# A change to a kernel

A Trainium2 kernel in raw Bass. Each change is traced through the code before it is run; then its result is given, and at the end why.

## The inputs

From the reference program:

~~~python
kernel_name = 'mk_vit_tower_d1_tok_img768_r4_ecd18a'
~~~

The reference program's inputs, by name, type and shape:

~~~text
x: float32 [2, 32, 128, 128]
L0_tok_conv_w: float32 [128, 32, 8, 8]
L0_tok_conv_b: float32 [128]
L0_tok_ln1_g: float32 [2, 128]
L0_tok_ln1_b: float32 [2, 128]
L0_tok_qkv_w: float32 [2, 128, 1536]
L0_tok_out_w: float32 [2, 512, 128]
L0_tok_out_b: float32 [2, 128]
L0_tok_ln2_g: float32 [2, 128]
L0_tok_ln2_b: float32 [2, 128]
L0_tok_ff1_w: float32 [2, 128, 512]
L0_tok_ff1_b: float32 [2, 512]
L0_tok_ff2_w: float32 [2, 512, 128]
L0_tok_ff2_b: float32 [2, 128]
L0_tok_lnf_g: float32 [128]
L0_tok_lnf_b: float32 [128]
L0_tok_head_w: float32 [128, 192]
L0_tok_head_b: float32 [192]
L0_attn_W_qkv: float32 [192, 576]
L0_attn_W_out: float32 [192, 192]
L0_attn_b_out: float32 [192]
L0_ffn_w_fc: float32 [768, 192]
L0_ffn_b_fc: float32 [768]
L0_ffn_w_proj: float32 [192, 768]
L0_ffn_b_proj: float32 [192]
L0_ffn_alpha_e: float32 [3]
L0_ffn_alpha_r: float32 [3]
~~~

## The kernel

This version passes the check below. Parts that the changes do not touch are left out, as marked.

~~~python
from contextlib import ExitStack
import numpy as np
import concourse.bass as bass
from concourse import mybir
F32 = mybir.dt.float32
F32R = mybir.dt.float32r
ALU = mybir.AluOpType
ACT = mybir.ActivationFunctionType
AX_X = mybir.AxisListType.X
P = 128
IMAGES, LAYERS = 2, 2
CHANNELS, SIDE, PATCH = 32, 128, 8
TOKENS = (SIDE // PATCH) ** 2
TILES = TOKENS // P
D = 128
KCONV = CHANNELS * PATCH * PATCH // P
HEADS, DH = 8, 64
INNER = HEADS * DH
PAIRS = INNER // P
FF = 512
FC = FF // P
E = 192
EC = 96
ECH = E // EC
H3, D3 = 12, 16
HMAX = 768
# ... lines 27 to 29 left out
SEG = 48
HSEG, ESEG = HMAX // SEG, E // SEG
EPS_LN, EPS_Z = 1e-5, 1e-6
STEPS = IMAGES * LAYERS
COL = {}
# ... lines 35 to 44 left out
def build(nc, small, embed0, patches1, qkv_w, rest_w, rows, mix, fc_w, proj_w, head_w, aqkv_w, aout_w, out):
    with ExitStack() as ctx:
# ... lines 47 to 50 left out
        def sems(name):
            return [sem(f"{name}{i}") for i in range(IMAGES)]
# ... lines 53 to 59 left out
        def col(name, n=0, parts=P):
            at = P + EC + COL[name][0] + n
            return small_sb[0:parts, at:at + 1]
# ... lines 63 to 65 left out
        qkvw = [sb("qkvw0", [P, 3 * INNER]), spare[:, 0:3 * INNER]]
        aqkvw = spare[0:EC, 3 * INNER:3 * INNER + ECH * 3 * E].rearrange("p (c n) -> p c n", c=ECH)
# ... lines 68 to 71 left out
        qkvw_parts = [parts(f"qkvw{l}", [P, 3 * INNER]) for l in range(LAYERS)]
        ff1w_parts = [parts(f"ff1w{l}", [P, FF]) for l in range(LAYERS)]
        aqkvw_parts = parts("aqkvw", [EC, ECH, 3 * E])
        fcw_parts = parts("fcw", [EC, ECH, HMAX])
# ... lines 76 to 91 left out
        fcw = fcw_raw
# ... lines 93 to 97 left out
        def ff1w_all(l):
            return restw[l][:, PAIRS * D:PAIRS * D + FF]
        def ff2w(l, c):
            at = PAIRS * D + FF + c * D
# ... lines 102 to 112 left out
        yT = per_image("yT", [P, TOKENS])
        yT_hi, yT_lo = (list(z) for z in zip(*(parts(f"yT{i}", [P, TOKENS]) for i in range(IMAGES))))
# ... lines 115 to 119 left out
        ktok = shared("ktok", [P, TILES, INNER])
        vtok = shared("vtok", [P, TILES, INNER])
        nqmax = per_image("nqmax", [P, TILES, HEADS])
# ... lines 123 to 144 left out
        bank = [ctx.enter_context(nc.psum_tensor(f"bank{i}", [P, 512], F32)) for i in range(8)]
        KB, QB, VB = bank[0:2], bank[2:4], bank[4:6]
        SB_, CB = bank[6], bank[7]
        loaded = {n: sem(f"loaded_{n}") for n in (
            ["small", "mix", "rows", "fc", "proj", "head", "aqkv", "aout", "patches1a", "patches1b"]
            + [f"embed{j}" for j in range(CONV_PIECES)]
            + [f"qkv{l}" for l in range(LAYERS)] + [f"rest{l}" for l in range(LAYERS)])}
# ... lines 152 to 155 left out
        mix_copied = sem("mix_copied")
        split_hi, split_lo = ({n: sem(f"{n}_{part}") for n in ("qkv0", "qkv1", "ff1_0", "ff1_1", "aqkv", "fc")}
                              for part in ("hi", "lo"))
        fc_mixed = sem("fc_mixed")
        mixed_weights = sem("mixed_weights")
        conv_done, embT_ready, emb_turned, x_ready = (sems(n) for n in ("conv_done", "embT_ready", "emb_turned", "x_ready"))
# ... lines 162 to 169 stand in the diff
        q_turned, qT_ready, ctx_done, ctxbd_ready, cw_done, rksum_ready, cw_ready, att_done = (
            sems(n) for n in ("q_turned", "qT_ready", "ctx_done", "ctxbd_ready", "cw_done", "rksum_ready",
                              "cw_ready", "att_done"))
        x_mid, ff1_done, hid_ready, ff2_done, x_new = (
            sems(n) for n in ("x_mid", "ff1_done", "hid_ready", "ff2_done", "x_new"))
        h_ready, hb_ready, h2_ready, outs_ready, stored = (
            sems(n) for n in ("h_ready", "hb_ready", "h2_ready", "outs_ready", "stored"))
        head_done, qk3_done, v3_done, qk3m_ready, qk3e_ready, qk3_ready, v3_ready = (
            sem(n) for n in ("head_done", "qk3_done", "v3_done", "qk3m_ready", "qk3e_ready", "qk3_ready", "v3_ready"))
        kv3_done, kv3_ready, ksum3_ready, qks3_ready, den3_sum, den3_ready, z3_ready, qz3_ready = (
            sem(n) for n in ("kv3_done", "kv3_ready", "ksum3_ready", "qks3_ready", "den3_sum", "den3_ready",
# ... lines 181 to 184 left out
        def LN1(l):
            return 2 * l
        def LN2(l):
            return 2 * l + 1
        LNF, LN3, LN4 = 2 * LAYERS, 2 * LAYERS + 1, 2 * LAYERS + 2
        block = ctx.enter_context(nc.Block())
        @block.sync
        def _(sp):
            sp.dma_start(small_sb[:], small).then_inc(loaded["small"], 16)
            per = KCONV // CONV_PIECES
            half = KCONV // 2
            for j in range(CONV_PIECES):
                sp.dma_start(embed_sb[:, j * per:(j + 1) * per, :],
                             embed0[:, j * per:(j + 1) * per, :]).then_inc(loaded[f"embed{j}"], 16)
                if j == 0:
                    sp.dma_start(mix_sb[:], mix).then_inc(loaded["mix"], 16)
            sp.dma_start(patches1_sb[:, 0:half, :], patches1[:, 0:half, :]).then_inc(loaded["patches1a"], 16)
            sp.dma_start(qkvw[0][:], qkv_w[0]).then_inc(loaded["qkv0"], 16)
            sp.dma_start(patches1_sb[:, half:, :], patches1[:, half:, :]).then_inc(loaded["patches1b"], 16)
            sp.dma_start(restw[0][:], rest_w[0]).then_inc(loaded["rest0"], 16)
            sp.dma_start(rows_sb[:], rows.to_broadcast([P, NROW])).then_inc(loaded["rows"], 16)
            sp.dma_start(projw_raw[:], proj_w).then_inc(loaded["proj"], 16)
            sp.dma_start(restw[1][:], rest_w[1]).then_inc(loaded["rest1"], 16)
            sp.dma_start(headw[:], head_w).then_inc(loaded["head"], 16)
            sp.dma_start(aoutw[:], aout_w).then_inc(loaded["aout"], 16)
            sp.wait_ge(conv_done[0], 1)
            sp.wait_ge(conv_done[1], 1)
            sp.dma_start(qkvw[1], qkv_w[1]).then_inc(loaded["qkv1"], 16)
            sp.dma_start(aqkvw, aqkv_w).then_inc(loaded["aqkv"], 16)
            sp.dma_start(fcw_raw, fc_w).then_inc(loaded["fc"], 16)
# ... lines 215 to 220 left out
        def _(pe):
# ... lines 222 to 231 left out
            def conv(i, dst, first=0, last=KCONV):
                for c in range(first, last):
                    if i == 0 and c % (KCONV // CONV_PIECES) == 0:
                        pe.wait_ge(loaded[f"embed{c // (KCONV // CONV_PIECES)}"], 16)
                    if i == 1 and c % (KCONV // 2) == 0:
                        pe.wait_ge(loaded["patches1a" if c == 0 else "patches1b"], 16)
# ... lines 238 to 247 left out
            def turn_norm(i, n, dst):
                pe.wait_ge(xn_ready[i], n + 1)
                for t in range(TILES):
                    if n <= LNF:
                        mm = nc.tensor.transpose(dst[:, t * P:(t + 1) * P], xn[i][:, t, 0:D], ident)
                    else:
                        for c in range(ECH):
                            at = c * TOKENS + t * P
                            mm = nc.tensor.transpose(dst[0:EC, at:at + P], xn[i][:, t, c * EC:(c + 1) * EC], ident)
                mm.then_inc(turned[i], 1)
            def qkv_k(l, i):
                pe.wait_ge(split_lo[f"qkv{l}"], 1)
                pe.wait_ge(yT_hi_ready[i], LN1(l) + 1)
                pe.wait_ge(yT_lo_ready[i], LN1(l) + 1)
                for b in range(2):
                    for c in range(2):
                        at = INNER + (2 * b + c) * P
# ... lines 265 to 267 left out
                    mm.then_inc(k_done[i], 1)
            def qkv_q(l, i):
                pe.wait_ge(split_lo[f"qkv{l}"], 2)
                for t in range(TILES):
                    weight_right(QB[t][:], lambda part, n: (yT_hi, yT_lo)[part][i][:, t * P:(t + 1) * P],
                                 lambda part, n: qkvw_parts[l][part][:, 0:INNER]).then_inc(q_done[i], 1)
            def qkv_v(l, i):
# ... lines 275 to 277 left out
                for t in range(TILES):
                    weight_right(VB[t][:], lambda part, n: (yT_hi, yT_lo)[part][i][:, t * P:(t + 1) * P],
                                 lambda part, n: qkvw_parts[l][part][:, 2 * INNER:3 * INNER]).then_inc(v_done[i], 1)
            def turn_k(l, i):
                pe.wait_ge(kexp_ready[i], PAIRS * (l + 1))
                for t in range(TILES):
                    for c in range(PAIRS):
                        mm = nc.tensor.transpose(KB[t][:, c * P:(c + 1) * P], kexp[i][:, c, t * P:(t + 1) * P], ident)
# ... lines 286 to 292 stand in the diff
                                              ktok[i][:, t, p * P:(p + 1) * P], start=(t == 0), stop=(t == TILES - 1))
                mm.then_inc(ctx_done[i], 1)
            def context_out(l, i):
                pe.wait_ge(loaded[f"rest{l}"], 16)
                pe.wait_ge(ctxbd_ready[i], 2 * (l + 1))
                for p in range(PAIRS):
                    mm = nc.tensor.matmul(VB[1][:, p * D:(p + 1) * D], ctxbd[i][:, p, :], outw(l, p),
                                          start=True, stop=True)
                mm.then_inc(cw_done[i], 1)
            def turn_q(l, i):
                for t in range(TILES):
                    pe.wait_ge(qn_ready[i], TILES * l + t + 1)
                    for c in range(PAIRS):
                        mm = nc.tensor.transpose(QB[t][:, c * P:(c + 1) * P], qn[i][:, t, c * P:(c + 1) * P], ident)
                    mm.then_inc(q_turned[i], 1)
            def attend(l, i, t):
                if t == 0:
                    pe.wait_ge(cw_ready[i], l + 1)
                pe.wait_ge(qT_ready[i], TILES * l + t + 1)
                for c in range(PAIRS):
                    mm = nc.tensor.matmul(VB[0][:, t * D:(t + 1) * D], qT[i][:, t, c * P:(c + 1) * P],
                                          cw[i][:, c, :], start=(c == 0), stop=(c == PAIRS - 1))
                if t == TILES - 1:
                    mm.then_inc(att_done[i], 1)
            def ff1(l, i):
                pe.wait_ge(split_lo[f"ff1_{l}"], 1)
                pe.wait_ge(yT_hi_ready[i], LN2(l) + 1)
                pe.wait_ge(yT_lo_ready[i], LN2(l) + 1)
# ... lines 321 to 327 left out
            def ff2(l, i):
                pe.wait_ge(hid_ready[i], FC * (l + 1))
                for t in range(TILES):
                    for c in range(FC):
                        mm = nc.tensor.matmul(SB_[:, t * D:(t + 1) * D], hid[i][:, c, t * P:(t + 1) * P],
                                              ff2w(l, c), start=(c == 0), stop=(c == FC - 1))
                mm.then_inc(ff2_done[i], 1)
            def mix_masks():
                pe.wait_ge(loaded["mix"], 16)
                pe.wait_ge(alpha_ready, 3)
                for c in range(ECH):
                    nc.tensor.matmul(SB_[0:EC, c * HSEG:(c + 1) * HSEG], alpha_mask_e[:, c * EC:(c + 1) * EC],
                                     mask_hseg, start=True, stop=True)
                for c in range(HC):
                    at = 64 + c * (ESEG + 1)
                    nc.tensor.matmul(SB_[:, at:at + ESEG + 1], mask_h[:, c * P:(c + 1) * P], alpha_eseg[:],
                                     start=True, stop=True)
                nc.tensor.matmul(SB_[:, 128:128 + E], alpha[:], mask_e, start=True, stop=True).then_inc(mix_psum, 1)
# ... lines 346 to 351 stand in the diff
                mm.then_inc(head_done, 1)
            def qkv3(i):
                pe.wait_ge(split_lo["aqkv"], 1)
                pe.wait_ge(yT_hi_ready[i], LN3)
                pe.wait_ge(yT_lo_ready[i], LN3)
                for t in range(TILES):
                    weight_right(QB[t][:, 0:2 * E],
                                 lambda part, c: (yT3_hi, yT3_lo)[part][i][:, c, t * P:(t + 1) * P],
                                 lambda part, c: aqkvw_parts[part][:, c, 0:2 * E], ECH).then_inc(qk3_done, 1)
                if i == 0:
                    pe.wait_ge(x_mid[1], LAYERS)
                else:
                    pe.wait_ge(h2_ready[0], 1)
                for t in range(TILES):
                    weight_right(VB[t][:, 0:E],
                                 lambda part, c: (yT3_hi, yT3_lo)[part][i][:, c, t * P:(t + 1) * P],
                                 lambda part, c: aqkvw_parts[part][:, c, 2 * E:3 * E], ECH).then_inc(v3_done, 1)
            def context3(i):
                pe.wait_ge(qk3_ready, TILES * i + TILES)
                for t in range(TILES):
                    mm = nc.tensor.matmul(KB[1][:, 0:E], ones[:], qk3[i][:, t, E:2 * E],
                                          start=(t == 0), stop=(t == TILES - 1))
                mm.then_inc(kv3_done, 1)
                pe.wait_ge(v3_ready, TILES * i + TILES)
                for c in range(ECH):
                    for t in range(TILES):
                        mm = nc.tensor.matmul(KB[0][0:EC, c * EC:(c + 1) * EC], v3[i][:, t, c * EC:(c + 1) * EC],
                                              qk3[i][:, t, E + c * EC:E + (c + 1) * EC],
                                              start=(t == 0), stop=(t == TILES - 1))
                mm.then_inc(kv3_done, 1)
            def context_out3(i):
                pe.wait_ge(loaded["aout"], 16)
                pe.wait_ge(kv3_ready, i + 1)
                for c in range(ECH):
                    mm = nc.tensor.matmul(VB[0][0:EC, c * E:(c + 1) * E], kv3[i][:, c, :], aoutw[:, c, :],
                                          start=True, stop=True)
                mm.then_inc(cw3_done, 1)
            def turn_q3(i):
                pe.wait_ge(qz3_ready, i + 1)
                for t in range(TILES):
                    for c in range(ECH):
                        at = c * TOKENS + t * P
# ... lines 394 to 403 left out
            def fc3(i, g):
                if g == 0:
                    pe.wait_ge(split_lo["fc"], ECH)
                    pe.wait_ge(yT_hi_ready[i], LN4)
                    pe.wait_ge(yT_lo_ready[i], LN4)
                if g == 2:
                    pe.wait_ge(hid3_ready, HC * i + 2)
                dst = (SB_, CB, SB_)[g]
                for j in range(2):
                    hc = 2 * g + j
                    mm = weight_left(dst[:, j * TOKENS:(j + 1) * TOKENS],
                                     lambda part, c: fcw_parts[part][:, c, hc * P:(hc + 1) * P],
                                     lambda part, c: (yT3_hi, yT3_lo)[part][i][:, c, :], ECH)
                mm.then_inc(fc_done, 1)
# ... lines 418 to 426 left out
            pe.wait_ge(loaded["small"], 16)
# ... lines 428 to 433 left out
            for s in range(STEPS):
                l, i = divmod(s, IMAGES)
                lp, ip = divmod(s - 1, IMAGES)
                if s == 0:
                    conv(1, QB[0], half, KCONV)
# ... lines 439 to 442 left out
                if s:
                    turn_norm(ip, LN2(lp), SB_)
                else:
                    embedding_to_tokens(1, CB)
                qkv_v(l, i)
                if s:
                    ff1(lp, ip)
                turn_k(l, i)
                context(l, i)
                if s:
                    ff2(lp, ip)
# ... lines 454 to 487 stand in the diff
                if g == 1:
                    pe.wait_ge(outs_ready[0], 1)
                fc3(1, g)
            proj3(1)
        @block.vector
        def _(dve):
            def norm_stats(i, n, src, width, ready, count):
                dve.wait_ge(ready, count)
                for t in range(TILES):
                    nc.vector.bn_stats(stats[i][:, t, :], src[:, t, 0:width]).then_inc(stats_done[i], 1)
                for t in range(TILES):
                    dve.wait_ge(stats_done[i], TILES * n + t + 1)
                    nc.vector.bn_aggr(mv[i][:, t, :], stats[i][:, t, :]).then_inc(mv_done[i], 1)
                dve.wait_ge(mv_done[i], TILES * (n + 1))
                nc.vector.tensor_scalar(var[i][:], mv[i][:, :, 1], EPS_LN, None, ALU.add).then_inc(var_ready[i], 1)
            def norm_apply(i, n, src, width):
                dve.wait_ge(rstd_ready[i], n + 1)
                for t in range(TILES):
# ... lines 506 to 520 stand in the diff
                nc.vector.tensor_copy(yT3_hi[i][:], src).then_inc(yT_hi_ready[i], 1)
                dve.wait_ge(yT_hi_ready[i], n)
                nc.vector.tensor_tensor(yT3_lo[i][:], src, yT3_hi[i][:].bitcast(F32),
                                        ALU.subtract).then_inc(yT_lo_ready[i], 1)
            def weight_low_part(name, n, raw, hi, lo):
                dve.wait_ge(split_hi[name], n)
                nc.vector.tensor_tensor(lo, raw, hi.bitcast(F32), ALU.subtract).then_inc(split_lo[name], 1)
            def x_from_embedding(i, bankof):
                dve.wait_ge(emb_turned[i], 1)
                nc.vector.tensor_copy(x[i][:].rearrange("p t d -> p (t d)"),
                                      bankof[:, 0:TILES * D]).then_inc(x_ready[i], 1)
            def k_max(l, i):
                for b in range(2):
                    dve.wait_ge(k_done[i], 2 * l + b + 1)
# ... lines 535 to 557 stand in the diff
                nc.vector.reciprocal(rksum[i][:], ksum[i][:]).then_inc(rksum_ready[i], 1)
            def context_scaled(l, i):
                dve.wait_ge(cw_done[i], l + 1)
                dve.wait_ge(rksum_ready[i], l + 1)
                nc.vector.scalar_tensor_tensor(out=cw[i][:], in0=VB[1][:].rearrange("p (c d) -> p c d", c=PAIRS),
                                               scalar=DH ** -0.5, in1=rksum[i][:].unsqueeze(2).to_broadcast([P, PAIRS, D]),
                                               op0=ALU.mult, op1=ALU.mult).then_inc(cw_ready[i], 1)
            def add_attention(l, i):
                dve.wait_ge(att_done[i], l + 1)
                dve.wait_ge(xb_ready[i], 2 * l + 1)
                nc.vector.tensor_tensor(x[i][:].rearrange("p t d -> p (t d)"), VB[0][:, 0:TILES * D],
                                        xb[i][:].rearrange("p t d -> p (t d)"), ALU.add).then_inc(x_mid[i], 1)
            def add_ff(l, i):
                dve.wait_ge(ff2_done[i], l + 1)
                dve.wait_ge(xb_ready[i], 2 * l + 2)
                nc.vector.tensor_tensor(x[i][:].rearrange("p t d -> p (t d)"), SB_[:, 0:TILES * D],
                                        xb[i][:].rearrange("p t d -> p (t d)"), ALU.add).then_inc(x_new[i], 1)
            def bias_row(name):
                return rows_sb[:, ROW[name]:ROW[name] + E].unsqueeze(1).to_broadcast([P, TILES, E])
            def h_from_head(i):
                dve.wait_ge(head_done, i + 1)
                dve.wait_ge(loaded["rows"], 16)
                nc.vector.tensor_tensor(h[i][:], KB[0][:, 0:TILES * E].rearrange("p (t e) -> p t e", t=TILES),
                                        bias_row("head_b"), ALU.add).then_inc(h_ready[i], 1)
            def phi3_min(i, t):
                dve.wait_ge(qk3_done, TILES * i + t + 1)
                nc.vector.tensor_scalar(qk3m[i][:, t, :], QB[t][:, 0:2 * E], 0.0, None,
                                        ALU.min).then_inc(qk3m_ready, 1)
            def phi3_sum(i, t):
                dve.wait_ge(qk3e_ready, TILES * i + t + 1)
                nc.vector.scalar_tensor_tensor(out=qk3[i][:, t, :], in0=QB[t][:, 0:2 * E], scalar=0.0,
                                               in1=qk3e[i][:, t, :], op0=ALU.max, op1=ALU.add).then_inc(qk3_ready, 1)
            def k3_sums(i):
                dve.wait_ge(kv3_done, 2 * i + 1)
                nc.vector.tensor_scalar(ksum3[i][:], KB[1][:, 0:E], 1.0, None, ALU.add).then_inc(ksum3_ready, 1)
# ... lines 593 to 597 left out
                nc.vector.tensor_reduce(den3[i][:],
                                        qks3[i].rearrange("p t (h d) -> p t h d", d=D3),
                                        AX_X, ALU.add).then_inc(den3_sum, 1)
                dve.wait_ge(den3_sum, i + 1)
                nc.vector.tensor_scalar(den3[i][:], den3[i][:], EPS_Z, None, ALU.add).then_inc(den3_ready, 1)
            def z3_apply(i):
                dve.wait_ge(den3_ready, i + 1)
                nc.vector.reciprocal(z3[i][:], den3[i][:]).then_inc(z3_ready, 1)
                dve.wait_ge(z3_ready, i + 1)
                nc.vector.tensor_tensor(qz3[i].rearrange("p t (h d) -> p t h d", d=D3), qk3_q(i),
                                        z3[i][:].unsqueeze(3).to_broadcast([P, TILES, H3, D3]), ALU.mult).then_inc(qz3_ready, 1)
            def qk3_q(i):
                return qk3[i][:, :, 0:E].rearrange("p t (h d) -> p t h d", d=D3)
            def kv3_masked(i):
                dve.wait_ge(kv3_done, 2 * i + 2)
                nc.vector.tensor_tensor(kv3[i][:], KB[0][0:EC, 0:ECH * EC].rearrange("p (c e) -> p c e", c=ECH),
                                        headmask.unsqueeze(1).to_broadcast([EC, ECH, EC]),
                                        ALU.mult).then_inc(kv3_ready, 1)
            def q3_to_sbuf(i):
                dve.wait_ge(qz3_turned, i + 1)
                nc.vector.tensor_copy(qzT3[i][:].rearrange("p c t -> p (c t)"),
                                      QB[0][0:EC, 0:ECH * TOKENS]).then_inc(qzT3_ready, 1)
# ... lines 620 to 624 left out
            def add_ff3(i):
                dve.wait_ge(proj_done, i + 1)
                dve.wait_ge(hb_ready[i], 2)
                nc.vector.tensor_tensor(outs[i][:].rearrange("p t e -> p (t e)"), CB[:, 0:TILES * E],
# ... lines 629 to 632 left out
            dve.wait_ge(loaded["mix"], 16)
# ... lines 634 to 637 left out
            nc.vector.tensor_scalar(alpha_eseg[:, ESEG:], ones[0:MIX, 0:1], alpha_e, alpha_r,
                                    ALU.mult, ALU.mult).then_inc(alpha_ready, 1)
            x_from_embedding(0, KB[1])
            norm_stats(0, LN1(0), x[0], D, x_ready[0], 1)
            for n, third in enumerate((1, 0, 2)):
                at = slice(third * INNER, (third + 1) * INNER)
# ... lines 644 to 649 stand in the diff
                if s:
                    add_attention(lp, ip)
                    norm_stats(ip, LN2(lp), x[ip], D, x_mid[ip], lp + 1)
# ... lines 653 to 713 stand in the diff
            norm_stats(1, LN4, h[1], E, h2_ready[1], 1)
            norm_apply(1, LN4, h[1], E)
            add_ff3(0)
            norm_out3(1, LN4, SB_)
            add_ff3(1)
        @block.scalar
        def _(act):
            def embedding_bias(i, bankof):
                act.wait_ge(conv_done[i], 1)
                nc.scalar.activation(embT[i][:], bankof[:, 0:TOKENS], ACT.Identity,
                                     bias=col("conv_b")).then_inc(embT_ready[i], 1)
            def copy_masks():
                act.wait_ge(mix_psum, 1)
                nc.scalar.activation(fc_mix[:].rearrange("p c s -> p (c s)"), SB_[0:EC, 0:ECH * HSEG],
                                     ACT.Copy).then_inc(mix_copied, 1)
                nc.scalar.activation(proj_mix[:].rearrange("p c s -> p (c s)"), SB_[:, 64:64 + HC * (ESEG + 1)],
                                     ACT.Copy).then_inc(mix_copied, 1)
                nc.scalar.activation(projb[:], SB_[:, 128:128 + E], ACT.Copy).then_inc(mix_copied, 1)
            def weight_high_part(name, raw, hi):
                nc.scalar.activation(hi, raw, ACT.Copy).then_inc(split_hi[name], 1)
            def k_exp(l, i):
                for c in range(PAIRS):
                    act.wait_ge(nkmax_ready[i], 2 * l + c // 2 + 1)
                    nc.scalar.activation(kexp[i][:, c, :], KB[c // 2][:, (c % 2) * TOKENS:(c % 2 + 1) * TOKENS],
                                         ACT.Exp, bias=nkmax[i][:, c:c + 1],
                                         accum_out=ksum[i][:, c:c + 1]).then_inc(kexp_ready[i], 1)
            def q_exp(l, i, t):
                act.wait_ge(qsub_ready[i], TILES * l + t + 1)
                nc.scalar.activation(q[i][:, t, :], q[i][:, t, :], ACT.Exp).then_inc(qexp_ready[i], 1)
# ... lines 743 to 748 stand in the diff
                for a in range(2):
                    src = VB[0][a * DH:(a + 1) * DH, :].rearrange("p (c d) -> p c d", c=PAIRS)
                    nc.scalar.activation(ctxbd[i][a * DH:(a + 1) * DH, :, a * DH:(a + 1) * DH],
                                         src[:, :, a * DH:(a + 1) * DH], ACT.Copy).then_inc(ctxbd_ready[i], 1)
            def q_to_sbuf(l, i, t):
                act.wait_ge(q_turned[i], TILES * l + t + 1)
                nc.scalar.activation(qT[i][:, t, :], QB[t][:], ACT.Copy).then_inc(qT_ready[i], 1)
            def gelu(l, i):
                for c in range(FC):
                    act.wait_ge(ff1_done[i], 2 * l + c // 2 + 1)
                    src = (SB_ if c < 2 else CB)
                    nc.scalar.activation(hid[i][:, c, :], src[:, (c % 2) * TOKENS:(c % 2 + 1) * TOKENS], ACT.Gelu,
                                         bias=col("ff1_b", l * FC + c)).then_inc(hid_ready[i], 1)
# ... lines 762 to 764 left out
            def v3_to_sbuf(i):
                for t in range(TILES):
                    act.wait_ge(v3_done, TILES * i + t + 1)
                    nc.scalar.activation(v3[i][:, t, :], VB[t][:, 0:E], ACT.Copy).then_inc(v3_ready, 1)
            def context3_to_sbuf(i):
                act.wait_ge(cw3_done, i + 1)
                nc.scalar.activation(cw3[i][:].rearrange("p c e -> p (c e)"), VB[0][0:EC, 0:ECH * E],
                                     ACT.Copy).then_inc(cw3_ready, 1)
            def gelu3(i, first, last):
                act.wait_ge(mixed_weights, 1)
                for hc in range(first, last):
                    act.wait_ge(fc_done, HC // 2 * i + hc // 2 + 1)
                    src = (SB_, CB, SB_)[hc // 2]
                    nc.scalar.activation(hid3[i][:, hc, :], src[:, (hc % 2) * TOKENS:(hc % 2 + 1) * TOKENS],
                                         ACT.Gelu_apprx_tanh, bias=fcb[:, hc:hc + 1]).then_inc(hid3_ready, 1)
            act.wait_ge(loaded["small"], 16)
            embedding_bias(0, KB[0])
            copy_masks()
            act.wait_ge(loaded["qkv0"], 16)
            for third in (1, 0, 2):
                at = slice(third * INNER, (third + 1) * INNER)
                weight_high_part("qkv0", qkvw[0][:, at], qkvw_parts[0][0][:, at])
            embedding_bias(1, QB[0])
            for s in range(STEPS):
# ... lines 789 to 815 stand in the diff
            gelu(1, 1)
            for t in range(TILES):
                phi3_exp(0, t)
            v3_to_sbuf(0)
            context3_to_sbuf(0)
# ... lines 821 to 828 stand in the diff
        def _(pool):
            def rsqrt(i, n):
                pool.wait_ge(var_ready[i], n + 1)
                nc.gpsimd.tensor_tensor(rstd[i][:], var[i][:], minus_half[:], ALU.pow).then_inc(rstd_ready[i], 1)
            def add_bias(i, name, l, ready, count):
                pool.wait_ge(loaded["rows"], 16)
                pool.wait_ge(ready, count)
                at = ROW[name] + l * D
                nc.gpsimd.tensor_tensor(xb[i][:], x[i][:], rows_sb[:, at:at + D].unsqueeze(1).to_broadcast([P, TILES, D]),
                                        ALU.add).then_inc(xb_ready[i], 1)
            def normalise_q(l, i, t):
                pool.wait_ge(rqsum_ready[i], TILES * l + t + 1)
                nc.gpsimd.tensor_tensor(qn[i][:, t, :].rearrange("p (h d) -> p h d", h=HEADS),
                                        q[i][:, t, :].rearrange("p (h d) -> p h d", h=HEADS),
                                        rqsum[i][:, t, :].unsqueeze(2).to_broadcast([P, HEADS, DH]),
# ... lines 844 to 848 left out
            def mix_biases():
                pool.wait_ge(mix_copied, 3)
                pool.wait_ge(loaded["rows"], 16)
# ... lines 852 to 855 left out
            def mix_fc():
                pool.wait_ge(loaded["fc"], 16)
                for c in range(ECH):
                    view = fcw[:, c, :].rearrange("p (s n) -> p s n", n=SEG)
                    last = nc.gpsimd.tensor_tensor(view, view, fc_mix[:, c, :].unsqueeze(2).to_broadcast([EC, HSEG, SEG]),
                                                   ALU.mult)
                last.then_inc(fc_mixed, 1)
            def mix_proj():
                pool.wait_ge(loaded["proj"], 16)
                for c in range(HC):
                    view = projw[:, c, :].rearrange("p (s n) -> p s n", n=SEG)
                    last = nc.gpsimd.tensor_tensor(view, view,
                                                   proj_mix[:, c, 0:ESEG].unsqueeze(2).to_broadcast([P, ESEG, SEG]),
                                                   ALU.mult)
                last.then_inc(mixed_weights, 1)
            def weight_low_part(name, n, raw, hi, lo):
                pool.wait_ge(split_hi[name], n)
                nc.gpsimd.tensor_tensor(lo, raw, hi.bitcast(F32), ALU.subtract).then_inc(split_lo[name], 1)
# ... lines 874 to 911 stand in the diff
            add_bias3(1, "b_out", rows_sb[:, ROW["b_out"]:ROW["b_out"] + E], h_ready[1])
            rsqrt(1, LN4)
            add_bias3(1, "b_proj", projb[:], h2_ready[1])
def _chunks(w, rows):
    return np.ascontiguousarray(w.reshape(w.shape[0] // rows, rows, w.shape[1]).transpose(1, 0, 2))
def kernel(**inputs):
# ... lines 918 to 920 left out
    T = "L0_tok_"
# ... lines 922 to 924 left out
    convT = a[T + "conv_w"].reshape(D, KCONV * P).T
# ... lines 926 to 936 left out
    rest = [np.concatenate([_chunks(a[T + "out_w"][l], P).reshape(P, -1), a[T + "ff1_w"][l],
# ... lines 938 to 958 left out
~~~

## The check

Each version is built for the chip and then run in the instruction-level simulator with its race detector on. The run must end, and the outputs must be finite and agree with the reference within bounds. A version can fail by a data race, a semaphore race, a deadlock, NaN or inf, wrong values, a read of memory that it has not written, or a refusal by the build. The simulator fills memory that was never written with NaN and refuses most reads of bytes that still belong to an earlier tile. The race detector takes semaphore waits and drains, with what follows from them, as order. Queue order serves between TensorE's matmuls and transposes, except in the row-tile case below; on another engine it does not order a compute instruction's write after an earlier compute instruction's read, whatever the distance. It also counts as data races, when nothing orders them, two engines on one PSUM bank and 32-partition quadrant, reads included; two matmuls from different row tiles of one tiling mode into one bank and quadrant; and two Pool instructions in which different Q7 cores both read or both write the same 16 partitions, the cores being counted from each operand's start partition. A wait on an engine's compute instruction covers its earlier compute instructions. Most reads of SBUF or PSUM bytes last written under another tensor's name are refused, padding included.

## Change 1, to the kernel above

~~~diff
--- before.py
+++ after.py
@@ -162,8 +162,9 @@
         stats_done, mv_done, var_ready, rstd_ready, xn_ready, turned, yT_ready, yT_hi_ready, yT_lo_ready = (
             sems(n) for n in ("stats_done", "mv_done", "var_ready", "rstd_ready", "xn_ready", "turned", "yT_ready",
                               "yT_hi_ready", "yT_lo_ready"))
-        xb_ready, k_done, nkmax_ready, kexp_ready, k_turned, ktok_ready = (
-            sems(n) for n in ("xb_ready", "k_done", "nkmax_ready", "kexp_ready", "k_turned", "ktok_ready"))
+        xb_ready, k_done, nkmax_ready, kexp_ready, k_turned, ktok_ready, ktok_odd_ready = (
+            sems(n) for n in ("xb_ready", "k_done", "nkmax_ready", "kexp_ready", "k_turned", "ktok_ready",
+                              "ktok_odd_ready"))
         v_done, vtok_ready, q_done, nqmax_ready, qsub_ready, qexp_ready, qsum_ready, rqsum_ready, qn_ready = (
             sems(n) for n in ("v_done", "vtok_ready", "q_done", "nqmax_ready", "qsub_ready", "qexp_ready",
                               "qsum_ready", "rqsum_ready", "qn_ready"))
@@ -286,7 +287,8 @@
                     mm.then_inc(k_turned[i], 1)
             def context(l, i):
                 pe.wait_ge(vtok_ready[i], TILES * (l + 1))
-                pe.wait_ge(ktok_ready[i], TILES * (l + 1))
+                pe.wait_ge(ktok_ready[i], l + 1)
+                pe.wait_ge(ktok_odd_ready[i], l + 1)
                 for p in range(PAIRS):
                     for t in range(TILES):
                         mm = nc.tensor.matmul(VB[0][:, p * P:(p + 1) * P], vtok[i][:, t, p * P:(p + 1) * P],
@@ -346,6 +348,8 @@
             def head(i):
                 pe.wait_ge(loaded["head"], 16)
                 pe.wait_ge(yT_ready[i], LNF + 1)
+                if i:
+                    pe.wait_ge(kv3_ready, 1)
                 for t in range(TILES):
                     mm = nc.tensor.matmul(KB[0][:, t * E:(t + 1) * E], yT[i][:, t * P:(t + 1) * P], headw[:],
                                           start=True, stop=True)
@@ -454,34 +458,30 @@
                 context_out(l, i)
                 turn_q(l, i)
                 attend(l, i, 0)
-                if s == 0:
-                    turn_norm(1 - i, LN1((s + 1) // 2), CB)
-                    attend(l, i, 1)
-                else:
-                    attend(l, i, 1)
-                    turn_norm(1 - i, LN1((s + 1) // 2), CB)
+                turn_norm(1 - i, LN1((s + 1) // 2), CB)
+                attend(l, i, 1)
             head(0)
             turn_norm(1, LN2(1), SB_)
             ff1(1, 1)
             turn_norm(0, LN3, KB[1])
+            ff2(1, 1)
             qkv3(0)
-            ff2(1, 1)
+            turn_norm(1, LNF, CB)
             context3(0)
+            head(1)
             context_out3(0)
-            turn_norm(1, LNF, CB)
-            head(1)
             turn_q3(0)
             attend3(0)
             turn_norm(1, LN3, KB[1])
             qkv3(1)
             turn_norm(0, LN4, SB_)
+            context3(1)
+            context_out3(1)
             fc3(0, 0)
             fc3(0, 1)
-            context3(1)
-            context_out3(1)
-            fc3(0, 2)
             turn_q3(1)
             attend3(1)
+            fc3(0, 2)
             proj3(0)
             turn_norm(1, LN4, SB_)
             for g in range(3):
@@ -506,15 +506,16 @@
                     last = nc.vector.tensor_scalar(xn[i][:, t, 0:width], src[:, t, 0:width], mv[i][:, t, 0:1],
                                                    rstd[i][:, t:t + 1], ALU.subtract, ALU.mult)
                 last.then_inc(xn_ready[i], 1)
-            def norm_out(i, n, bankof, g, b, split=True):
+            def norm_out(i, n, bankof, g, b):
                 dve.wait_ge(turned[i], n + 1)
                 nc.vector.tensor_scalar(yT[i][:], bankof[:, 0:TOKENS], g, b, ALU.mult, ALU.add).then_inc(yT_ready[i], 1)
-                if split:
-                    dve.wait_ge(yT_ready[i], n + 1)
-                    nc.vector.tensor_copy(yT_hi[i][:], yT[i][:]).then_inc(yT_hi_ready[i], 1)
-                    dve.wait_ge(yT_hi_ready[i], n + 1)
-                    nc.vector.tensor_tensor(yT_lo[i][:], yT[i][:], yT_hi[i][:].bitcast(F32),
-                                            ALU.subtract).then_inc(yT_lo_ready[i], 1)
+            def norm_out_hi(i, n):
+                dve.wait_ge(yT_ready[i], n + 1)
+                nc.vector.tensor_copy(yT_hi[i][:], yT[i][:]).then_inc(yT_hi_ready[i], 1)
+            def norm_out_lo(i, n):
+                dve.wait_ge(yT_hi_ready[i], n + 1)
+                nc.vector.tensor_tensor(yT_lo[i][:], yT[i][:], yT_hi[i][:].bitcast(F32),
+                                        ALU.subtract).then_inc(yT_lo_ready[i], 1)
             def norm_out3(i, n, bankof):
                 dve.wait_ge(turned[i], n + 1)
                 src = bankof[0:EC, 0:ECH * TOKENS].rearrange("p (c t) -> p c t", c=ECH)
@@ -535,23 +536,25 @@
                     nc.vector.tensor_reduce(nkmax[i][:, 2 * b:2 * b + 2],
                                             KB[b][:].rearrange("p (c t) -> p c t", c=2), AX_X, ALU.max,
                                             negate=True).then_inc(nkmax_ready[i], 1)
+            def q_max(l, i, t):
+                dve.wait_ge(q_done[i], TILES * l + t + 1)
+                nc.vector.tensor_reduce(nqmax[i][:, t, :], QB[t][:].rearrange("p (h d) -> p h d", h=HEADS),
+                                        AX_X, ALU.max, negate=True).then_inc(nqmax_ready[i], 1)
             def q_shift(l, i, t):
-                dve.wait_ge(q_done[i], TILES * l + t + 1)
-                heads = QB[t][:].rearrange("p (h d) -> p h d", h=HEADS)
-                nc.vector.tensor_reduce(nqmax[i][:, t, :], heads, AX_X, ALU.max,
-                                        negate=True).then_inc(nqmax_ready[i], 1)
                 dve.wait_ge(nqmax_ready[i], TILES * l + t + 1)
-                nc.vector.tensor_tensor(q[i][:, t, :].rearrange("p (h d) -> p h d", h=HEADS), heads,
+                nc.vector.tensor_tensor(q[i][:, t, :].rearrange("p (h d) -> p h d", h=HEADS),
+                                        QB[t][:].rearrange("p (h d) -> p h d", h=HEADS),
                                         nqmax[i][:, t, :].unsqueeze(2).to_broadcast([P, HEADS, DH]),
                                         ALU.add).then_inc(qsub_ready[i], 1)
             def q_sum(l, i, t):
                 dve.wait_ge(qexp_ready[i], TILES * l + t + 1)
                 nc.vector.tensor_reduce(qsum[i][:, t, :], q[i][:, t, :].rearrange("p (h d) -> p h d", h=HEADS),
                                         AX_X, ALU.add).then_inc(qsum_ready[i], 1)
+            def q_inverse_sum(l, i, t):
                 dve.wait_ge(qsum_ready[i], TILES * l + t + 1)
                 nc.vector.reciprocal(rqsum[i][:, t, :], qsum[i][:, t, :]).then_inc(rqsum_ready[i], 1)
             def k_to_sbuf(l, i, t):
-                dve.wait_ge(k_turned[i], TILES * l + t + 1)
+                dve.wait_ge(k_turned[i], TILES * l + 1)
                 nc.vector.tensor_copy(ktok[i][:, t, :], KB[t][:]).then_inc(ktok_ready[i], 1)
             def k_inverse_sum(l, i):
                 dve.wait_ge(kexp_ready[i], PAIRS * (l + 1))
@@ -644,6 +647,8 @@
                 weight_low_part("qkv0", n + 1, qkvw[0][:, at], qkvw_parts[0][0][:, at], qkvw_parts[0][1][:, at])
             norm_apply(0, LN1(0), x[0], D)
             norm_out(0, LN1(0), CB, col("ln1_g", 0), col("ln1_b", 0))
+            norm_out_hi(0, LN1(0))
+            norm_out_lo(0, LN1(0))
             for s in range(STEPS):
                 l, i = divmod(s, IMAGES)
                 lp, ip = divmod(s - 1, IMAGES)
@@ -653,61 +658,73 @@
                 k_max(l, i)
                 if s:
                     norm_apply(ip, LN2(lp), x[ip], D)
+                q_max(l, i, 0)
+                if s:
+                    norm_out(ip, LN2(lp), SB_, col("ln2_g", lp), col("ln2_b", lp))
                 q_shift(l, i, 0)
                 if s:
-                    norm_out(ip, LN2(lp), SB_, col("ln2_g", lp), col("ln2_b", lp))
+                    norm_out_hi(ip, LN2(lp))
+                q_max(l, i, 1)
+                if s:
+                    norm_out_lo(ip, LN2(lp))
                 q_shift(l, i, 1)
                 if s == 0:
                     x_from_embedding(1, CB)
-                    norm_stats(1, LN1(0), x[1], D, x_ready[1], 1)
                 q_sum(l, i, 0)
-                for t in range(TILES):
-                    k_to_sbuf(l, i, t)
+                k_to_sbuf(l, i, 0)
+                q_inverse_sum(l, i, 0)
                 q_sum(l, i, 1)
                 k_inverse_sum(l, i)
+                q_inverse_sum(l, i, 1)
                 if s:
                     add_ff(lp, ip)
                     norm_stats(ip, LN1(lp + 1), x[ip], D, x_new[ip], lp + 1)
+                else:
+                    norm_stats(1, LN1(0), x[1], D, x_ready[1], 1)
                 context_scaled(l, i)
                 norm_apply(1 - i, LN1((s + 1) // 2), x[1 - i], D)
                 last = s == STEPS - 1
                 g, b = ("lnf_g", "lnf_b") if last else ("ln1_g", "ln1_b")
-                norm_out(1 - i, LN1((s + 1) // 2), CB, col(g, (s + 1) // 2 % LAYERS), col(b, (s + 1) // 2 % LAYERS),
-                         split=not last)
+                norm_out(1 - i, LN1((s + 1) // 2), CB, col(g, (s + 1) // 2 % LAYERS), col(b, (s + 1) // 2 % LAYERS))
+                if not last:
+                    norm_out_hi(1 - i, LN1((s + 1) // 2))
+                    norm_out_lo(1 - i, LN1((s + 1) // 2))
             add_attention(1, 1)
             norm_stats(1, LN2(1), x[1], D, x_mid[1], LAYERS)
             h_from_head(0)
             norm_stats(0, LN3, h[0], E, h_ready[0], 1)
             norm_apply(1, LN2(1), x[1], D)
             norm_out(1, LN2(1), SB_, col("ln2_g", 1), col("ln2_b", 1))
+            norm_out_hi(1, LN2(1))
+            norm_out_lo(1, LN2(1))
             norm_apply(0, LN3, h[0], E)
             norm_out3(0, LN3, KB[1])
+            add_ff(1, 1)
+            norm_stats(1, LNF, x[1], D, x_new[1], LAYERS)
             for t in range(TILES):
                 phi3_min(0, t)
+            norm_apply(1, LNF, x[1], D)
+            norm_out(1, LNF, CB, col("lnf_g"), col("lnf_b"))
             for t in range(TILES):
                 phi3_sum(0, t)
-            add_ff(1, 1)
-            norm_stats(1, LNF, x[1], D, x_new[1], LAYERS)
+            kv3_masked(0)
             k3_sums(0)
-            kv3_masked(0)
-            norm_apply(1, LNF, x[1], D)
-            norm_out(1, LNF, CB, col("lnf_g"), col("lnf_b"), split=False)
-            z3_apply(0)
             h_from_head(1)
             norm_stats(1, LN3, h[1], E, h_ready[1], 1)
+            z3_apply(0)
+            norm_apply(1, LN3, h[1], E)
             q3_to_sbuf(0)
+            norm_out3(1, LN3, KB[1])
             add_attention3(0)
             norm_stats(0, LN4, h[0], E, h2_ready[0], 1)
-            norm_apply(1, LN3, h[1], E)
-            norm_out3(1, LN3, KB[1])
+            for t in range(TILES):
+                phi3_min(1, t)
             norm_apply(0, LN4, h[0], E)
             for t in range(TILES):
-                phi3_min(1, t)
+                phi3_sum(1, t)
             norm_out3(0, LN4, SB_)
-            for t in range(TILES):
-                phi3_sum(1, t)
+            kv3_masked(1)
             k3_sums(1)
-            kv3_masked(1)
             z3_apply(1)
             q3_to_sbuf(1)
             add_attention3(1)
@@ -743,6 +760,9 @@
             def v_to_sbuf(l, i, t):
                 act.wait_ge(v_done[i], TILES * l + t + 1)
                 nc.scalar.activation(vtok[i][:, t, :], VB[t][:], ACT.Copy).then_inc(vtok_ready[i], 1)
+            def k_to_sbuf(l, i, t):
+                act.wait_ge(k_turned[i], TILES * l + t + 1)
+                nc.scalar.activation(ktok[i][:, t, :], KB[t][:], ACT.Copy).then_inc(ktok_odd_ready[i], 1)
             def context_blocks(l, i):
                 act.wait_ge(ctx_done[i], l + 1)
                 act.wait_ge(zeroed, 1)
@@ -789,27 +809,27 @@
                 l, i = divmod(s, IMAGES)
                 lp, ip = divmod(s - 1, IMAGES)
                 k_exp(l, i)
-                for t in range(TILES):
-                    q_exp(l, i, t)
+                q_exp(l, i, 0)
                 for t in range(TILES):
                     v_to_sbuf(l, i, t)
+                q_exp(l, i, 1)
+                k_to_sbuf(l, i, 1)
                 if s:
                     gelu(lp, ip)
                 context_blocks(l, i)
                 for t in range(TILES):
                     q_to_sbuf(l, i, t)
-                if i == 0:
-                    act.wait_ge(loaded[f"rest{l}"], 16)
-                    weight_high_part(f"ff1_{l}", ff1w_all(l), ff1w_parts[l][0][:])
+                if s < LAYERS:
+                    act.wait_ge(loaded[f"rest{s}"], 16)
+                    weight_high_part(f"ff1_{s}", ff1w_all(s), ff1w_parts[s][0][:])
                 if s == 0:
                     act.wait_ge(loaded["qkv1"], 16)
                     for third in (1, 0, 2):
                         at = slice(third * INNER, (third + 1) * INNER)
                         weight_high_part("qkv1", qkvw[1][:, at], qkvw_parts[1][0][:, at])
-                if s == 1:
+                if s == 2:
                     act.wait_ge(loaded["aqkv"], 16)
                     weight_high_part("aqkv", aqkvw, aqkvw_parts[0][:])
-                if s == 2:
                     act.wait_ge(fc_mixed, 1)
                     for c in range(ECH):
                         weight_high_part("fc", fcw[:, c, :], fcw_parts[0][:, c, :])
@@ -821,8 +841,8 @@
             for t in range(TILES):
                 phi3_exp(1, t)
             v3_to_sbuf(1)
+            context3_to_sbuf(1)
             gelu3(0, 0, 4)
-            context3_to_sbuf(1)
             gelu3(0, 4, HC)
             gelu3(1, 0, HC)
         @block.gpsimd
@@ -874,38 +894,47 @@
             pool.wait_ge(loaded["small"], 16)
             pool.wait_ge(consts_set, 2)
             rsqrt(0, LN1(0))
+            def third(w, n):
+                at = (1, 0, 2)[n] * INNER
+                return w[:, at:at + INNER]
+            def qkv1_low_part(n):
+                weight_low_part("qkv1", n + 1, third(qkvw[1], n), third(qkvw_parts[1][0], n), third(qkvw_parts[1][1], n))
             for s in range(STEPS):
                 l, i = divmod(s, IMAGES)
                 lp, ip = divmod(s - 1, IMAGES)
                 if s:
                     rsqrt(ip, LN2(lp))
                     add_bias(ip, "ff2_b", lp, x_mid[ip], lp + 1)
+                if s == 1:
+                    for n in range(2):
+                        qkv1_low_part(n)
+                if s == 2:
+                    weight_low_part("ff1_1", 1, ff1w_all(1), ff1w_parts[1][0][:], ff1w_parts[1][1][:])
+                if s == 3:
+                    weight_low_part("aqkv", 1, aqkvw, aqkvw_parts[0][:], aqkvw_parts[1][:])
                 for t in range(TILES):
                     normalise_q(l, i, t)
                 if l == 0:
                     add_bias(i, "out_b", 0, x_ready[i], 1)
                 else:
                     add_bias(i, "out_b", l, x_new[i], l)
+                if s == 1:
+                    qkv1_low_part(2)
+                if s == 2:
+                    mix_fc()
+                if s == 3:
+                    weight_low_part("fc", 1, fcw[:, 0, :], fcw_parts[0][:, 0, :], fcw_parts[1][:, 0, :])
                 rsqrt(1 - i, LN1((s + 1) // 2))
-                if i == 0:
-                    weight_low_part(f"ff1_{l}", 1, ff1w_all(l), ff1w_parts[l][0][:], ff1w_parts[l][1][:])
                 if s == 0:
-                    for n, third in enumerate((1, 0, 2)):
-                        at = slice(third * INNER, (third + 1) * INNER)
-                        weight_low_part("qkv1", n + 1, qkvw[1][:, at], qkvw_parts[1][0][:, at], qkvw_parts[1][1][:, at])
+                    weight_low_part("ff1_0", 1, ff1w_all(0), ff1w_parts[0][0][:], ff1w_parts[0][1][:])
                     mix_biases()
-                if s == 1:
-                    mix_fc()
-                    weight_low_part("aqkv", 1, aqkvw, aqkvw_parts[0][:], aqkvw_parts[1][:])
-                if s == 2:
-                    for c in range(ECH):
-                        weight_low_part("fc", c + 1, fcw[:, c, :], fcw_parts[0][:, c, :], fcw_parts[1][:, c, :])
-                    mix_proj()
             rsqrt(1, LN2(1))
             rsqrt(0, LN3)
             add_bias(1, "ff2_b", 1, x_mid[1], LAYERS)
+            weight_low_part("fc", 2, fcw[:, 1, :], fcw_parts[0][:, 1, :], fcw_parts[1][:, 1, :])
+            rsqrt(1, LNF)
             add_bias3(0, "b_out", rows_sb[:, ROW["b_out"]:ROW["b_out"] + E], h_ready[0])
-            rsqrt(1, LNF)
+            mix_proj()
             rsqrt(1, LN3)
             rsqrt(0, LN4)
             add_bias3(0, "b_proj", projb[:], h2_ready[0])
~~~

### Trace

1. Hunks in order.
- Semaphores: `ktok_odd_ready`, one per image, added.
- `context`: waits `ktok_ready >= l + 1` and `ktok_odd_ready >= l + 1`.
- `head`: for i=1 waits `kv3_ready >= 1`; bank KB[0].
- PE loop: `turn_norm(..., CB)` between the two `attend` calls for every s. PE tail: `ff2(1,1)`, `turn_norm(1,LNF)`, `head(1)`, `context3(1)`, `context_out3(1)`, `fc3(0,2)` moved.
- DVE: `norm_out` split in three; `q_shift` loses `q_max`; `q_sum` loses `q_inverse_sum`; `k_to_sbuf` waits `TILES*l + 1`; loop and tail reordered.
- ACT: new `k_to_sbuf` for t=1 (KB[1] to ktok); `ff1_1` high part at s=1, `aqkv` at s=2; `context3_to_sbuf(1)` earlier.
- Pool: low parts, `mix_fc` and `mix_proj` spread over steps; helper `third`.

2. ktok counts. DVE calls `k_to_sbuf(l,i,0)` once per (l,i), so `ktok_ready[i]` is 1 after l=0 and 2 after l=1. ACT calls `k_to_sbuf(l,i,1)` once, with the same counts on the other semaphore. The waits ask for l+1 each. `turn_k` increments inside its t loop: TILES*l+1 means KB[0] is filled, and +2 means KB[1]. PE may fill KB[1] while DVE reads KB[0], but those are separate banks. Both semaphores have one incrementing engine.

3. Reuse of ktok and KB. ktok is `shared`, so step s+1 may overwrite the bytes that context s reads. Both writers first wait on `k_turned` of step s+1, issued on PE after context s; a wait covers PE's earlier instructions. KB[1] is rewritten by the next `qkv_k`, or by `turn_norm(0,LN3,KB[1])` in the tail. Both come after `context` has waited for ACT's read. The ACT Copy takes PSUM to SBUF into a tensor declared like vtok, whose copy has the same form.

4. q split, s=1. DVE: `q_max(0)` after q_done 1, `norm_out`, `q_shift(0)` after nqmax_ready 1, `norm_out_hi`, `q_max(1)` after q_done 2, `norm_out_lo`, `q_shift(1)` after nqmax_ready 2. Can QB[0] be overwritten before `q_shift(0)` reads it? `turn_q` waits `qn_ready`, which follows rqsum, qsum, qexp and qsub, so no. `q_inverse_sum` keeps its qsum_ready wait. The lines placing `qkv_q` (439 to 442) are left out; the old DVE order already needed q_done 1 before `norm_out`.

5. norm pieces. `norm_out(n)` rewrites yT[i] that `norm_out_lo(n-1)` read. DVE queue order alone does not serve for this. But PE waits `yT_lo_ready` in `qkv_k` or `ff1` before the next `turn_norm`, and `norm_out` waits `turned`, which closes it. The hi and lo pieces are called for LN1(0), LN2 and LN1(1), and skipped for LNF; `norm_out3` uses n, not n+1, so `yT_hi_ready` reaches LN3=5 after four splits plus one. No caller still passes `split`.

6. Loop deadlock, s=1 and s=3. ACT runs k_exp, q_exp 0, two v copies, q_exp 1, k copy 1, gelu. PE runs qkv_v, ff1, turn_k, context, ff2. ff1 needs `norm_out_lo`, which DVE issues before `q_shift(1)` and which waits only on PE's `turn_norm`, issued earlier. ACT's k copy needs turn_k, after ff1. q_sum(1) needs q_exp(1), which needs v_done, already issued. add_ff needs ff2, which needs gelu, whose predecessors all move. No cycle forms.

7. `turn_norm(1-i, ..., CB)` before `attend(l,i,1)`. It waits xn_ready from `norm_apply`, after `context_scaled`, whose cw_done PE has issued. Pool's `rsqrt` follows normalise_q and add_bias, neither needing attend 1. CB was read by gelu, and ff2 waited hid_ready. At s=0, CB was read by `x_from_embedding(1)` before `norm_apply(1)`. `norm_stats(1,LN1(0))` moved later is still ahead of that apply, with no Pool wait in front of it.

8. Weights on Pool. qkv1 low parts 1, 2, 3 all come at s=1, and ACT wrote the high ones at the end of s=0; `qkv_k(1,0)` is at s=2. The order in `third` is (1,0,2), as on ACT, and `third` slices the same operands as before. ff1_1: high at s=1, low at s=2, used by PE at s=3. aqkv: high at s=2, low at s=3. fc: Pool `mix_fc` at s=2 comes before its `rsqrt`. ACT waits `fc_mixed` at the end of s=2, after every q_exp and gelu that Pool's earlier work needs; no cycle. fc low parts use counts 1 and 2, and `fc3` waits 2. `fc_mix` is covered by `mix_copied >= 3` in `mix_biases` at s=0.

9. Tail banks, image 0. KB[1]: LN3 output, released by yT_lo LN3 in `qkv3(0)`, then the k-sum of `context3(0)`. Its reader `k3_sums(0)` now comes after `kv3_masked(0)`. Does the next KB[1] write, `turn_norm(1,LN3,KB[1])`, wait for it? It waits xn_ready from `norm_apply(1,LN3)`, later on DVE, so that wait covers the read. KB[0]: `context3(0)` writes it, and `head(1)` would overwrite it next; `pe.wait_ge(kv3_ready, 1)` closes that. `h_from_head(1)` precedes `norm_apply(1,LN3)`, so `context3(1)` may write KB[0].

10. Tail progress, DVE against PE. `norm_out(1,LNF)` stands before `phi3_sum(0)`; PE issues that transpose before `context3(0)`. Pool's `rsqrt(1,LNF)` now precedes add_bias3 and follows only the fc low part. `h_from_head(1)` needs `head(1)`, which needs `kv3_masked(0)`, earlier on DVE. `z3_apply(0)` follows and PE has only `context_out3(0)` before `turn_q3(0)`. `norm_out3(1,LN3)` comes after `q3_to_sbuf(0)`, which attend3(0) needs. `add_attention3(0)` precedes `phi3_min(1)`, and `qkv3(1)` waits h2_ready[0] only for V.

11. Late tail. `turn_norm(0,LN4,SB_)` needs `norm_apply(0,LN4)`, after `phi3_min(1)`: satisfied. `context3(1)` needs phi3_sum(1) and v3; ACT has phi3_exp(1) and the v3 copies before context3_to_sbuf(1), itself before gelu3. `fc3(0,0)` waits yT_lo LN4, freeing SB_; CB was freed by yT_ready in `head(1)`. `fc3(0,2)` waits hid3_ready 2. gelu3 waits mixed_weights 1, from mix_biases at s=0; count 2 is from mix_proj, which only follows h_ready[0]. VB[0] in `context_out3(1)` was released through v3_ready. attend3's lines (394 to 403) are left out and are not guessed at.

12. Statistics reuse. Each later `norm_stats(i, ...)` comes after a `turned[i]` wait that follows the previous `norm_apply(i)`: LNF after norm_out LN2, LN3 after norm_out LNF, LN4 after norm_out3 LN3. The mv and xn writes are therefore ordered.

13. Weighing. No fault stands in the printed lines. The riskiest new access is `head(1)` overwriting KB[0] while `kv3_masked(0)` may be reading it, closed by `pe.wait_ge(kv3_ready, 1)`; next is ACT's read of KB[1], closed by `ktok_odd_ready` in `context`. The residual risk is aliasing in unseen allocations. The forecast is a pass.

Verdict before the run: it passes the check (chance of passing: 85 in 100).

### Result

The version passed the check.

## Why change 1 passed

A near version deadlocked:

~~~text
DeadlockException: Deadlock detected!
simulate(): machine quiescent with 41 timeline(s) still parked — deadlock:
  core 0 I-1025: parked on SemWait { wait: SyncWait { sync_type: semaphore, id: 152, ant_name: Some("rstd_ready1"), wait_mode: sem_ge_imm, wait_value: Some(3), wait_reg: None }, receive_overhead_ns: 7 }
  core 0 I-1378: parked on SemWait { wait: SyncWait { sync_type: semaphore, id: 195, ant_name: Some("q_turned0"), wait_mode: sem_ge_imm, wait_value: Some(3), wait_reg: None }, receive_overhead_ns: 8 }
[cut]
~~~

From that version to this one:

~~~diff
--- before.py
+++ after.py
@@ -820,7 +820,7 @@
                 for t in range(TILES):
                     q_to_sbuf(l, i, t)
-                if i == 0:
-                    act.wait_ge(loaded[f"rest{l}"], 16)
-                    weight_high_part(f"ff1_{l}", ff1w_all(l), ff1w_parts[l][0][:])
+                if s < LAYERS:
+                    act.wait_ge(loaded[f"rest{s}"], 16)
+                    weight_high_part(f"ff1_{s}", ff1w_all(s), ff1w_parts[s][0][:])
                 if s == 0:
                     act.wait_ge(loaded["qkv1"], 16)
~~~

The riskiest spot is Pool's queue at s = 2. There `weight_low_part("ff1_1", 1, ...)` now stands before `normalise_q`, and it starts with `pool.wait_ge(split_hi[name], n)`.

Passing version: `if s < LAYERS:` with LAYERS = 2 makes ACT issue the ff1_1 high part at the end of s = 1. Besides ACT's earlier work of s = 0 and s = 1, that part waits only for `loaded["rest1"]`, whose DMA SP issues before its `conv_done` waits. Pool's wait at s = 2 therefore needs nothing from s = 2.

Near version: `if i == 0:` put that high part at s = 2, behind `q_to_sbuf`. The cycle was:
- Pool waits for `split_hi["ff1_1"]`.
- ACT stands at `q_turned0` >= 3 (TILES*1 + 0 + 1, so l = 1, i = 0, s = 2).
- PE's `turn_q` waits for `qn_ready`.
- `qn_ready` comes from Pool's `normalise_q`, behind the first wait.

The message fits: it prints `q_turned0` with 3, and `rstd_ready1` with 3, which is `norm_apply(1, LN1(1))`, needing a Pool `rsqrt` later in s = 2. Pool's own parked wait is in the cut part, so that link is read from the code.

The rule comes from the code: each engine meets its waits in program order, so a wait must not stand ahead of work that its own increment depends on.

On a chip. No chip run of this version is shown, and a pass in the simulator leaves that open.

The trace in hindsight. The forecast was right. Step 8 decided it: "ff1_1: high at s=1, low at s=2, used by PE at s=3". It gave the order but did not trace the cycle that this order avoids.

False in wording, without effect on the outcome:
- Step 6, "waits only on PE's turn_norm": `norm_out_lo` waits `yT_hi_ready`, and stands behind `q_max` calls that wait `q_done`.
- Step 10, "follows only the fc low part": `rsqrt(1, LNF)` also follows `rsqrt(1, LN2(1))`, `rsqrt(0, LN3)` and `add_bias`.
- Step 11, "which only follows h_ready[0]": `mix_proj` also follows `rsqrt(1, LNF)` and waits for `loaded["proj"]`.

Resting on left-out lines, among others: the place of `qkv_k` in steps 3, 5 and 8, of `qkv_q` in step 4, and attend3 in step 11. The pass settles the aliasing doubt of step 13 for the simulator only.

To carry over. When a weight split's second half moves ahead of a step's main work on one engine, check that the first half's increment is issued on the other engine before that engine's first wait on the same step's work.
